# A change to a kernel

A Trainium2 kernel in raw Bass. Each change is traced through the code before it is run; then its result is given, and at the end why.

## The inputs

From the reference program:

~~~python
kernel_name = 'mk_xattn_ffn_d4_seqx_r4_b1e87c'
~~~

The reference program's inputs, by name, type and shape:

~~~text
x: float32 [16, 256, 256]
ctx_1024: float32 [16, 77, 256]
mask_1x1xSxS2_bk0: bool [1, 1, 256, 77]
L0_xattn_Wq: float32 [256, 256]
L0_xattn_bq: float32 [256]
L0_xattn_Wk: float32 [256, 256]
L0_xattn_bk: float32 [256]
L0_xattn_Wv: float32 [256, 256]
L0_xattn_bv: float32 [256]
L0_xattn_Wo: float32 [256, 256]
L0_xattn_bo: float32 [256]
L0_ffn_Wg: float32 [256, 1024]
L0_ffn_bg: float32 [1024]
L0_ffn_Wu: float32 [256, 1024]
L0_ffn_bu: float32 [1024]
L0_ffn_Wd: float32 [1024, 256]
L0_ffn_bd: float32 [256]
L0_ffn_Wq: float32 [256, 512]
L0_ffn_keys: float32 [4, 64, 2, 64]
L0_ffn_down_embed: float32 [1024, 256]
L0_ffn_up_embed: float32 [1024, 256]
L1_xattn_Wq: float32 [256, 256]
L1_xattn_bq: float32 [256]
L1_xattn_Wk: float32 [256, 256]
L1_xattn_bk: float32 [256]
L1_xattn_Wv: float32 [256, 256]
L1_xattn_bv: float32 [256]
L1_ffn_wqkv: float32 [2, 256, 1536]
L1_ffn_q_scale: float32 [2, 64]
L1_ffn_k_scale: float32 [2, 64]
L1_ffn_wo: float32 [2, 512, 256]
L1_ffn_ln_g: float32 [2, 256]
L1_ffn_ln_b: float32 [2, 256]
L1_ffn_w1: float32 [2, 256, 1364]
L1_ffn_b1: float32 [2, 1364]
L1_ffn_w2: float32 [2, 682, 256]
L1_ffn_b2: float32 [2, 256]
L2_xattn_W_q: float32 [256, 256]
L2_xattn_W_k: float32 [256, 256]
L2_xattn_W_v: float32 [256, 256]
L2_xattn_W_o: float32 [256, 256]
L2_ffn_W_fc: float32 [1024, 256]
L2_ffn_ln_w: float32 [1024]
L2_ffn_ln_b: float32 [1024]
L2_ffn_W_proj: float32 [256, 1024]
L3_xattn_wq: float32 [256, 256]
L3_xattn_bq: float32 [256]
L3_xattn_wk: float32 [256, 256]
L3_xattn_bk: float32 [256]
L3_xattn_wv: float32 [256, 256]
L3_xattn_bv: float32 [256]
L3_xattn_wo: float32 [256, 256]
L3_xattn_bo: float32 [256]
L3_ffn_router_w: float32 [8, 256]
L3_ffn_sg: float32 [512, 256]
L3_ffn_su: float32 [512, 256]
L3_ffn_sd: float32 [256, 512]
L3_ffn_eg: float32 [8, 512, 256]
L3_ffn_eu: float32 [8, 512, 256]
L3_ffn_ed: float32 [8, 256, 512]
~~~

## The kernel

This version passes the check below. Parts that the changes do not touch are left out, as marked.

~~~python
import concourse.bass as bass
from concourse import mybir
from contextlib import ExitStack
F32 = mybir.dt.float32
U8 = mybir.dt.uint8
ALU = mybir.AluOpType
ACT = mybir.ActivationFunctionType
AXIS_X = mybir.AxisListType.X
P = 128
D = 256
KD = D // P
NB = 16
TOK = 256
NT = TOK // P
# ... lines 15 to 45 left out
    at, out = 0, {}
# ... lines 47 to 77 left out
class Link:
    def __init__(self, make, name, kinds=("ready",)):
        self.sems = [make(f"{name}_{kind}") for kind in kinds]
        self.ready, self.free = self.sems[0], self.sems[-1]
        self.base, self.uses, self.total = {}, {}, 1
    def plan(self, stage, uses, rounds):
        self.uses[stage] = uses.split()
        self.base[stage] = self.total
        self.total += rounds * len(self.uses[stage])
    def n(self, stage, round_, use=None):
        uses = self.uses[stage]
        return self.base[stage] + round_ * len(uses) + (uses.index(use) if use else 0)
# ... lines 90 to 95 left out
def build(nc, a, out, nb=NB, stages=STAGES):
    with ExitStack() as ctx:
        program(nc, a, out, nb, stages, ctx)
def program(nc, a, out, nb, stages, ctx):
# ... lines 100 to 115 left out
    def view(at, shape, pattern=None, base=arena, parts=P, **sizes):
# ... lines 117 to 119 left out
        v = base[0:parts, at:at + n]
# ... lines 121 to 124 left out
    class Area:
        def __init__(self, at, base=arena):
            self.at, self.base = at, base
        def take(self, *shape, parts=P):
            v = view(self.at, shape, base=self.base, parts=parts)
# ... lines 130 to 133 left out
            assert self.at <= self.base.shape[1], self.at
# ... lines 135 to 142 left out
    def bank(b, n=512, parts=P):
        return psum[0:parts, b, 0:n]
# ... lines 145 to 154 left out
    for s, at in (("L1a", AT_L1A), ("L1b", AT_L1B)):
# ... lines 156 to 168 left out
    B = [Link(sem, f"bank{b}", ("ready", "free")) for b in range(8)]
# ... lines 170 to 182 left out
    def by_turns(*programs):
        live = list(programs)
        while live:
# ... lines 186 to 191 left out
        for _ in pair[1][name + "_head"](eng, 0):
# ... lines 193 to 202 left out
    def plan_uses(s, n, banks, **others):
        for b, uses in banks.items():
            B[b].plan(s, uses, n)
        for name, uses in others.items():
            link(name).plan(s, uses, n)
    FFNS = {}
    zeroed = sem("zeroed")
    def weight_loads(s):
# ... lines 211 to 217 left out
        for n, dst in W[s].items():
# ... lines 219 to 222 left out
            elif n == "keys":
# ... lines 224 to 240 left out
    for s in stages:
        for n, after in LOADED_FOR[s].items():
            k = len([x for x in stages if after and STAGES.index(x) <= STAGES.index(after)])
# ... lines 244 to 252 left out
    class Front:
# ... lines 254 to 275 left out
        def ln_apply(self, dve, s, i, src, use="T"):
# ... lines 277 to 285 left out
        def transpose_h(self, pe, s, i):
            b = self.bank
            pe.wait_ge(b.free, b.n(s, i, "T"))
# ... lines 289 to 294 left out
        def copy_hT(self, act, s, i):
            b = self.bank
            act.wait_ge(b.ready, b.n(s, i, "T") + 1)
            act.activation(self.hT[:].rearrange("p a b -> p (a b)"), bank(self.bank_at), ACT.Copy).then_inc(b.free, 1)
        def need_hT(self, pe, s, i):
            pe.wait_ge(self.bank.free, self.bank.n(s, i, "T") + 1)
# ... lines 301 to 307 left out
    def cross_stream(s, x, area, sm, steps, n, X_of, context_of, done, masks=None):
# ... lines 309 to 313 left out
        c0 = 4 * x
        t, Ob, ahead = (B[c0], B[c0 + 1]), B[c0 + 2], B[c0 + 3]
        Sb = t[0]
        context, contextT, KT = area.take(D, parts=S2), area.take(KD, S2), area.take(KD, S2)
        Kd, V, QT = area.take(H, S2), area.take(H, HD + 1, parts=S2), area.take(KD, TOK)
        at = area.at
        Pj = [area.take(H, S2) for _ in range(NT)]
        O, OT = view(at, (NT, D)), view(at + NT * D, (KD, TOK))
        PT = area.take(H, P, parts=S2)
        nmax, rden = sm.take(NT, H), sm.take(NT, H)
        f.plan(s, n)
        plan_uses(s, n, {c0: "Q S0 S1 t00 t02 t10 t12 OT", c0 + 1: "t01 t03 t11 t13 Y", c0 + 2: "O0 O1",
                               c0 + 3: "T c K V"},
# ... lines 327 to 402 left out
        def pe_values(pe, i, more):
# ... lines 404 to 425 left out
            pe.wait_ge(t[1].free, t[1].n(s, i, "Y"))
# ... lines 427 to 471 left out
        def act_values(act, i, more):
            for j in range(NT):
                for g in range(NG):
                    b = t[g % 2]
                    act.wait_ge(b.ready, b.n(s, i, f"t{j}{g}") + 1)
                    act.activation(PT[:, g * GRP:(g + 1) * GRP, :].rearrange("p a b -> p (a b)"),
                                   bank(c0 + g % 2, parts=S2), ACT.Copy).then_inc(b.free, 1)
# ... lines 479 to 550 left out
        def dve_values(dve, i, more):
# ... lines 552 to 567 left out
            dve.wait_ge(t[1].ready, t[1].n(s, i, "Y") + 1)
            xt = X_of(i).rearrange("p t d -> p (t d)")
            dve.tensor_tensor(xt, bank(c0 + 1), xt, ALU.add).then_inc(t[1].free, 1)
            dve.wait_ge(t[1].free, t[1].n(s, i, "Y") + 1)
# ... lines 572 to 582 left out
    def cross(s, stage, areas, done):
# ... lines 584 to 602 left out
        def sp(sp):
            begin(sp, stage)
            for p in pair:
                p["sync_first"](sp)
            load_weights(sp, stage)
# ... lines 608 to 611 left out
        def pe(pe):
            begin(pe, stage)
# ... lines 614 to 619 left out
        def act(act):
            begin(act, stage)
# ... lines 622 to 625 left out
        def pool(pool):
            begin(pool, stage)
# ... lines 628 to 632 left out
        def dve(dve):
            begin(dve, stage)
# ... lines 635 to 648 left out
    def single(s):
# ... lines 650 to 653 left out
        def stream(x):
# ... lines 655 to 657 left out
            context, contextT, KT = area.take(D, parts=S2), area.take(KD, S2), area.take(KD, S2)
            V, QT = area.take(D, parts=S2), area.take(KD, TOK)
            E, ET = area.take(NT, S2), area.take(NT, P, parts=S2)
            mx, nmax, den, rden = (sm.take(NT) for _ in range(4))
            f.plan(s, nb // 2)
            plan_uses(s, nb // 2, {c0: "Q t", c0 + 1: "c K V", c0 + 2: "S O", c0 + 3: "T"},
                      **{f"context{x}": "c", f"nmax{x}": "S", f"E{x}": "S"})
            context_l, nl, El = link(f"context{x}"), link(f"nmax{x}"), link(f"E{x}")
            def free(eng, k, i, use):
                eng.wait_ge(b[k].free, b[k].n(s, i, use))
            def ready(eng, k, i, use):
                eng.wait_ge(b[k].ready, b[k].n(s, i, use) + 1)
            def taken(eng, k, i, use):
                eng.wait_ge(b[k].free, b[k].n(s, i, use) + 1)
# ... lines 672 to 703 left out
            def pe_tail(pe, i):
                taken(pe, 0, i, "Q")
# ... lines 706 to 718 left out
                taken(pe, 0, i, "t")
                taken(pe, 1, i, "V")
# ... lines 721 to 768 left out
            def dve_tail(dve, i):
# ... lines 770 to 778 left out
                taken(dve, 2, i, "S")
# ... lines 780 to 784 left out
                taken(dve, 2, i, "O")
# ... lines 786 to 830 left out
    def ternary(s):
# ... lines 832 to 841 left out
        def stream(x):
# ... lines 843 to 848 left out
            plan_uses(s, nb // 2, {c0: "f0 c0 Y", c0 + 1: "c1", c0 + 2: "f1 c2", c0 + 3: "T c3"},
# ... lines 850 to 866 left out
            def pe_tail(pe, i):
# ... lines 868 to 879 left out
                pe.wait_ge(b[0].free, b[0].n(s, i, "Y"))
# ... lines 881 to 925 left out
            def dve_tail(dve, i):
# ... lines 927 to 943 left out
                dve.wait_ge(b[0].ready, b[0].n(s, i, "Y") + 1)
                xt = XR[:, i, x].rearrange("p a b -> p (a b)")
                dve.tensor_tensor(xt, bank(c0), xt, ALU.add).then_inc(b[0].free, 1)
                dve.wait_ge(b[0].free, b[0].n(s, i, "Y") + 1)
# ... lines 948 to 998 left out
                steps[0] = step = Steps()
                halves(pair, "dve", dve, i, more)
                dve.wait_ge(dve_steps, step.done)
                dve.sem_clear(dve_steps)
        return dict(tensor=pe, scalar=act, gpsimd=pool, vector=dve)
    FFNS["L2f"] = ternary
    def beside(s, sx, sf, cross, ffn, attended, steps, store=False):
        def alone(name, eng):
            for part in (cross[name + "_first"](eng), cross[name + "_scores"](eng, 0), cross[name + "_values"](eng, 0, True)):
                for _ in part:
                    pass
        def loops(eng):
            if nb > 2:
                with eng.Fori(0, nb - 2) as i:
                    yield i, True, True
            yield nb - 2, True, False
            yield nb - 1, False, False
        def both(name, eng, i, more, further):
            def attention():
                if more:
                    yield from cross[name + "_scores"](eng, i + 1)
                    yield from cross[name + "_values"](eng, i + 1, further)
            by_turns(attention(), ffn[name](eng, i, more))
        def sp(sp):
            begin(sp, s)
            y = out.rearrange("(b t p) d -> b p t d", p=P, t=NT)
            cross["sync_first"](sp)
            load_weights(sp, s)
            cross["sync_next"](sp, 1)
            for i, _, further in loops(sp):
                if further:
                    cross["sync_next"](sp, i + 2)
                if store:
                    sp.wait_ge(updated, number[s] * nb + i + 1)
                    sp.dma_start(y[i], X[:, i]).then_inc(stored, 16)
        def pe(pe):
            begin(pe, s)
            pe.wait_ge(loaded["base"], LOADS["base"])
            pe.wait_ge(made, 1)
            pe.wait_ge(loaded[sx], LOADS[sx])
            alone("pe", pe)
            pe.wait_ge(loaded[sf], LOADS[sf])
            transpose_h(pe, sf, 0)
            for args in loops(pe):
                both("pe", pe, *args)
        def act(act):
            begin(act, s)
            act.wait_ge(loaded["base"], LOADS["base"])
            alone("act", act)
            copy_hT(act, sf, 0)
            for args in loops(act):
                both("act", act, *args)
        def pool(pool):
            begin(pool, s)
            pool.wait_ge(loaded["base"], LOADS["base"])
            pool.wait_ge(made, 1)
            alone("pool", pool)
            ln_power(pool, sf, 0)
            for args in loops(pool):
                both("pool", pool, *args)
        def dve(dve):
            begin(dve, s)
            steps[0] = step = Steps()
            alone("dve", dve)
            dve.wait_ge(attended, 1)
            dve.wait_ge(loaded["rest"], LOADS["rest"])
            ln_stats(dve, sf, 0, step, X[:, 0])
            ln_apply(dve, sf, 0, X[:, 0])
            dve.wait_ge(dve_steps, step.done)
            dve.sem_clear(dve_steps)
            for args in loops(dve):
                steps[0] = step = Steps()
                both("dve", dve, *args)
                dve.wait_ge(dve_steps, step.done)
                dve.sem_clear(dve_steps)
        return dict(sync=sp, tensor=pe, scalar=act, gpsimd=pool, vector=dve)
    def routed(s):
        sx = "L3x"
        NC = FF3 // P
# ... lines 1078 to 1083 stand in the diff
        sorted_h = nc.dram_tensor("L3_sorted", (NS * P, D), F32).ap()
        sorted_y = nc.dram_tensor("L3_sorted_out", (NS * P, D), F32).ap()
        zeros = view(AT_ZERO, (ZEROS // D, D))
        area = Area(WORK_L3)
        at = area.at
        H_all = area.take(NK, D)
        index, index_f = area.take(NK, 8).bitcast(mybir.dt.uint32), area.take(NK, 2)
        gap, tanh, weight = area.take(NK), area.take(NK), area.take(NK, 2)
        place_u = area.take(NK, 2).bitcast(mybir.dt.uint32)
        dead = Area(0, rows)
        gate = [dead.take(2, TOK) for _ in range(2)]
        chosen, places, product, top = dead.take(2, NK, NE), dead.take(NK, NE), dead.take(NK, NE), dead.take(NK, 8)
        dead = Area(CONST_AT["band"][0], consts)
        before = [dead.take(2 * NK, NE) for _ in range(2)]
        sm = Area(0, small)
        starts, begins = sm.take(NS, NE), sm.take(NS)
        count, padded = sm.take(NE), sm.take(NE)
        dead = Area(0, front[0].h[:].rearrange("p a b -> p (a b)"))
        earlier, ones = dead.take(P), dead.take(P)
        weights_at, weights_at_u = dead.take(NS), dead.take(NS).bitcast(mybir.dt.uint32)
        offset = [dead.take(2 * NE) for _ in range(2)]
        mid = Area(AT_L3X)
        hidden = [mid.take(NC, TOK) for _ in range(2)]
        tiles = Area(at)
        slots = [tiles.take(D) for _ in range(HS_RING)]
        slotsT = [tiles.take(KD, P) for _ in range(2)]
# ... lines 1110 to 1116 stand in the diff
            "L3_normed", "L3_gap", "L3_routed", "L3_placed", "L3_scattered"))
        scanned, tanh_made, begins_made = (sem(n) for n in ("L3_scanned", "L3_tanh", "L3_begins"))
        slot_in = [sem(f"L3_slots{r}") for r in range(HS_RING)]
        y_stored = [sem(f"L3_stored{r}") for r in range(Y_RING)]
        pick_in = [sem(f"L3_picked{r}") for r in range(PICK_RING)]
        for x in range(2):
# ... lines 1123 to 1132 stand in the diff
        def ready(eng, b, stage, i, use):
            eng.wait_ge(B[b].ready, B[b].n(stage, i, use) + 1)
        def taken(eng, b, stage, i, use):
# ... lines 1136 to 1141 stand in the diff
            for t in range(0, NS, ZEROS // D):
                n = min(ZEROS // D, NS - t)
                sp.dma_start(sorted_h[t * P:(t + n) * P].rearrange("(t p) d -> p t d", p=P), zeros[:, 0:n, :]).then_inc(zeroed_rows, 16)
            sp.wait_ge(attended, nb)
            for e in range(LAST, NE + 1):
                for dst, src in expert_loads(e):
                    sp.dma_start(dst, src).then_inc(loaded["last"], 16)
# ... lines 1149 to 1156 stand in the diff
                taken(sp, 6, "L3t", 0, f"t{t}")
                sp.dma_start(sorted_y[t * P:(t + 1) * P], y_out[t % Y_RING]).then_inc(y_stored[t % Y_RING], 16)
                if t + HS_RING < NS:
                    ready(sp, 2, "L3t", 0, f"t{t}")
                    load(t + HS_RING)
            y = out.rearrange("(b t p) d -> b p t d", p=P, t=NT)
            for i in range(nb):
                sp.wait_ge(updated, number[s] * nb + i + 1)
                sp.dma_start(y[i], X[:, i]).then_inc(stored, 16)
        def route_pe(pe, i):
            x, c0, r = stream_of(i)
            f = front[x]
            free(pe, c0 + 2, "L3r", r, "T")
            pe.wait_ge(normed, i + 1)
            for k in range(KD):
                for j in range(NT):
                    ins = pe.transpose(psum[:, c0 + 2, k * TOK + j * P:k * TOK + (j + 1) * P], H_all[:, NT * i + j, k * P:(k + 1) * P], ident)
            ins.then_inc(B[c0 + 2].ready, 1)
        def logits_pe(pe, i):
            x, c0, r = stream_of(i)
            taken(pe, c0 + 2, "L3r", r, "T")
            free(pe, c0 + 3, "L3r", r, "logits")
            for j in range(NT):
                for k in range(KD):
                    ins = pe.matmul(psum[:, c0 + 3, j * NE:(j + 1) * NE], front[x].hT[:, k, j * P:(j + 1) * P], router[:, k, :],
                                    start=k == 0, stop=k == KD - 1)
            ins.then_inc(B[c0 + 3].ready, 1)
        def rank_pe(pe):
            pe.wait_ge(scanned, 1)
            free(pe, 3, "L3k", 0, "rank")
            flat = [b[:].rearrange("p a b -> p (a b)") for b in before]
            last = (2 * NK - 1) * NE
            pe.matmul(psum[:, 3, 0:NK * NE], earlier, product.rearrange("p a b -> p (a b)"), start=True, stop=False)
# ... lines 1190 to 1217 stand in the diff
                                    start=m == 0, stop=m == NC - 1)
            ins.then_inc(B[c0 + 3].ready, 1)
        def tile_T(pe, t):
            free(pe, 2, "L3t", 0, f"t{t}")
            pe.wait_ge(slot_in[t % HS_RING], 16 * (t // HS_RING + 1))
            for k in range(KD):
                ins = pe.transpose(psum[:, 2, k * P:(k + 1) * P], slots[t % HS_RING][:, k * P:(k + 1) * P], ident)
            ins.then_inc(B[2].ready, 1)
        def tile_up(pe, t, at, q):
            b = 4 * (t % 2) + q
            free(pe, b, "L3t", 0, f"t{t}")
            if q == 0:
                taken(pe, 2, "L3t", 0, f"t{t}")
            for k in range(KD):
                ins = pe.matmul(bank(b), slotsT[t % 2][:, k, :], arena[:, bass.ds(at + (q * KD + k) * FF3, FF3)],
                                start=k == 0, stop=k == KD - 1)
            ins.then_inc(B[b].ready, 1)
        def tile_turn(pe, t):
            free(pe, 3, "L3t", 0, f"t{t}")
            taken(pe, 4 * (t % 2) + 1, "L3t", 0, f"t{t}")
            for m in range(NC):
                ins = pe.transpose(psum[:, 3, m * P:(m + 1) * P], prod[t % 2][:, m * P:(m + 1) * P], ident)
            ins.then_inc(B[3].ready, 1)
        def tile_down(pe, t, at):
            free(pe, 6, "L3t", 0, f"t{t}")
            taken(pe, 3, "L3t", 0, f"t{t}")
            for m in range(NC):
                ins = pe.matmul(psum[:, 6, 0:D], prodT[t % 2][:, m, :], arena[:, bass.ds(at + 2 * KD * FF3 + m * D, D)],
                                start=m == 0, stop=m == NC - 1)
            ins.then_inc(B[6].ready, 1)
        def pe(pe):
            attention["tensor"](pe)
            pe.wait_ge(loaded["L3f"], LOADS["L3f"])
            route_pe(pe, 0)
            for i in range(nb):
                if i + 1 < nb:
                    route_pe(pe, i + 1)
# ... lines 1255 to 1262 stand in the diff
                    shared_down(pe, i - 1)
            for e in range(EARLY, LAST):
                pe.wait_ge(loaded[f"L3f_expert{e}"], LOADS[f"L3f_expert{e}"])
# ... lines 1266 to 1272 stand in the diff
                tile_up(pe, t, at[t % 2], 0)
                if t:
                    tile_turn(pe, t - 1)
                if t + 1 < NS:
                    tile_T(pe, t + 1)
                tile_up(pe, t, at[t % 2], 1)
                if t:
# ... lines 1280 to 1287 stand in the diff
            attention["scalar"](act)
            for i in range(nb):
# ... lines 1290 to 1312 stand in the diff
                    ready(act, 4 * (t % 2) + 1, "L3t", 0, f"t{t - 2}")
                act.activation(slotsT[t % 2].rearrange("p a b -> p (a b)"), psum[:, 2, 0:KD * P], ACT.Copy).then_inc(B[2].free, 1)
            take_T(0)
            for t in range(NS + 1):
                if t < NS:
                    b = 4 * (t % 2)
                    ready(act, b, "L3t", 0, f"t{t}")
                    if t > 1:
                        taken(act, b + 1, "L3t", 0, f"t{t - 2}")
                    act.activation(silu_g[t % 2], bank(b), ACT.Silu).then_inc(B[b].free, 1)
                if t:
                    ready(act, 3, "L3t", 0, f"t{t - 1}")
                    if t > 2:
                        ready(act, 6, "L3t", 0, f"t{t - 3}")
# ... lines 1327 to 1332 stand in the diff
            pool.iota(begins, [[P, NS]], base=0, channel_multiplier=0, allow_small_or_imprecise_dtypes=True).then_inc(begins_made, 1)
            for i in range(nb):
                x, c0, r = stream_of(i)
                front[x].ln_power(pool, "L3r", r)
            pool.wait_ge(placed, 1)
            pool.wait_ge(zeroed_rows, 16 * -(-NS // (ZEROS // D)))
            for t in range(NK):
                for q in range(2):
                    pool.indirect_dma_start(sorted_h, bass.IndirectOffsetOnAxis(place_u[:, t, q:q + 1], 0), H_all[:, t, :], None).then_inc(sorted_rows, 16)
            for r in range(Y_RING):
                pool.wait_ge(y_stored[r], 16 * len(range(r, NS, Y_RING)))
            for t in range(NK):
                for q in range(2):
                    n = 2 * t + q
                    if n >= PICK_RING:
                        pool.wait_ge(pick_in[n % PICK_RING], 16 * (n // PICK_RING))
                    pool.indirect_dma_start(picked[:, t, q, :], None, sorted_y, bass.IndirectOffsetOnAxis(place_u[:, t, q:q + 1], 0)).then_inc(pick_in[n % PICK_RING], 16)
        def route_dve(dve, step):
            stats = lambda i: front[i % 2].ln_stats(dve, "L3r", i // 2, step, X[:, i])
            stats(0)
            for i in range(nb):
                x, c0, r = stream_of(i)
                f = front[x]
                if i + 1 < nb:
                    stats(i + 1)
                dve.wait_ge(f.rstd_l.ready, f.rstd_l.n("L3r", r) + 1)
                for j in range(NT):
                    ins = dve.tensor_scalar(H_all[:, NT * i + j, :], X[:, i, j, :], f.moments[:, j, 0:1], f.rstd[:, j:j + 1],
                                            ALU.subtract, ALU.mult)
                ins.then_inc(normed, 1)
                if i:
                    choose(dve, i - 1, step)
            choose(dve, nb - 1, step)
        def choose(dve, i, step):
            x, c0, r = stream_of(i)
            dve.wait_ge(dve_steps, step.done)
            ready(dve, c0 + 3, "L3r", r, "logits")
            dve.memset(pad[:, 6:7], 0.0).then_inc(dve_steps, step.one())
            for j in range(NT):
                dve.max(top[:, NT * i + j, :], psum[:, c0 + 3, j * NE:(j + 1) * NE]).then_inc(dve_steps, step.one())
            dve.wait_ge(dve_steps, step.done)
            dve.memset(pad[:, 6:7], 0.0).then_inc(dve_steps, step.one())
            for j in range(NT):
                ins = dve.max_index(index[:, NT * i + j, :], top[:, NT * i + j, :], psum[:, c0 + 3, j * NE:(j + 1) * NE])
            ins.then_inc(B[c0 + 3].free, 1)
        def place_dve(dve, step):
            def then(ins):
                ins.then_inc(dve_steps, step.one())
            def settle():
                dve.wait_ge(dve_steps, step.done)
            for x in range(2):
                taken(dve, 4 * x + 3, "L3r", nb // 2 - 1, "logits")
            dve.tensor_tensor(gap, top[:, :, 0], top[:, :, 1], ALU.subtract).then_inc(turned, 1)
            then(dve.tensor_copy(index_f, index[:, :, 0:2]))
            for b in before:
                then(dve.memset(b[:, 0:NK, :], 0.0))
            then(dve.memset(ones, 1.0))
            then(dve.tensor_scalar(earlier, const("causal"), 0.0, None, ALU.is_lt))
            for o in offset:
                then(dve.memset(o[:, 0:NE], 0.0))
            settle()
            for q in range(2):
                then(dve.tensor_tensor(chosen[:, q], const("iota").unsqueeze(1).broadcast_to([P, NK, NE]),
                                       index_f[:, :, q].unsqueeze(2).broadcast_to([P, NK, NE]), ALU.is_equal))
            settle()
            then(dve.tensor_tensor(product, chosen[:, 0], chosen[:, 1], ALU.add))
            settle()
            then(dve.tensor_copy(before[0][:, NK:2 * NK, :], product))
            settle()
            n, k = 1, 0
            while n < NK:
                ins = dve.tensor_tensor(before[1 - k][:, NK:2 * NK, :], before[k][:, NK:2 * NK, :], before[k][:, NK - n:2 * NK - n, :], ALU.add)
                n, k = 2 * n, 1 - k
                then(ins)
                settle()
            assert k == 1
            dve.memset(pad[:, 6:7], 0.0).then_inc(scanned, 1)
            ready(dve, 3, "L3k", 0, "rank")
            dve.wait_ge(begins_made, 1)
            then(dve.tensor_copy(count, psum[:, 3, NK * NE:(NK + 1) * NE]))
            settle()
            used = product.rearrange("p a b -> p (a b)").rearrange("p (a b) -> p a b", b=NK)
            then(dve.tensor_tensor(used, begins[:, 0:NK].unsqueeze(1).broadcast_to([P, NE, NK]), count.unsqueeze(2).broadcast_to([P, NE, NK]), ALU.is_lt))
            settle()
            then(dve.tensor_reduce(padded, used, AXIS_X, ALU.add))
            settle()
            then(dve.tensor_scalar(offset[0][:, NE:2 * NE], padded, float(P), None, ALU.mult))
            settle()
            n, k = 1, 0
            while n < NE:
                then(dve.tensor_tensor(offset[1 - k][:, NE:2 * NE], offset[k][:, NE:2 * NE], offset[k][:, NE - n:2 * NE - n], ALU.add))
                n, k = 2 * n, 1 - k
                settle()
            first = offset[k][:, NE - 1:2 * NE - 1]
            dve.tensor_tensor(places, psum[:, 3, 0:NK * NE].rearrange("p (a b) -> p a b", b=NE),
                              first.unsqueeze(1).broadcast_to([P, NK, NE]), ALU.add).then_inc(B[3].free, 1)
            then(dve.tensor_tensor(starts, first.unsqueeze(1).broadcast_to([P, NS, NE]), begins.unsqueeze(2).broadcast_to([P, NS, NE]), ALU.is_le))
            settle()
            taken(dve, 3, "L3k", 0, "rank")
            place_f = index_f
            for q in range(2):
                then(dve.tensor_tensor(product, chosen[:, q], places, ALU.mult))
                settle()
                then(dve.tensor_reduce(place_f[:, :, q], product, AXIS_X, ALU.add))
                settle()
            dve.tensor_copy(place_u, place_f).then_inc(placed, 1)
            then(dve.tensor_reduce(weights_at, starts, AXIS_X, ALU.add))
            settle()
            then(dve.tensor_scalar(weights_at, weights_at, float(EXPERT_W), None, ALU.mult))
            settle()
            dve.tensor_copy(weights_at_u, weights_at).then_inc(routed_n, 1)
            dve.wait_ge(tanh_made, 1)
            then(dve.tensor_scalar(weight[:, :, 0], tanh, 0.5, 0.5, ALU.mult, ALU.add))
# ... lines 1446 to 1461 stand in the diff
            ready(dve, 6, "L3t", 0, f"t{t}")
            if t >= Y_RING:
                dve.wait_ge(y_stored[t % Y_RING], 16 * (t // Y_RING))
            dve.tensor_copy(y_out[t % Y_RING], psum[:, 6, 0:D]).then_inc(B[6].free, 1)
        def dve(dve):
            dve.wait_ge(updated, number[s] * nb)
            dve.memset(zeros, 0.0).then_inc(zero_made, 1)
            attention["vector"](dve)
            step = Steps()
# ... lines 1471 to 1481 stand in the diff
                ready(dve, b + 1, "L3t", 0, f"t{t}")
                if t > 1:
                    ready(dve, 3, "L3t", 0, f"t{t - 2}")
                dve.tensor_tensor(prod[t % 2], bank(b + 1), silu_g[t % 2], ALU.mult).then_inc(B[b + 1].free, 1)
                if t:
# ... lines 1487 to 1494 stand in the diff
                        n = 2 * k + q
                        dve.wait_ge(pick_in[n % PICK_RING], 16 * (n // PICK_RING + 1))
                        ins = dve.scalar_tensor_tensor(X[:, i, j, :], picked[:, k, q, :], weight[:, k, q:q + 1], X[:, i, j, :], ALU.mult, ALU.add)
                        if q == 0:
                            ins.then_inc(dve_steps, step.one())
# ... lines 1500 to 1505 stand in the diff
        sx, sf = "L0x", "L0f"
        wt = W[sf]
        NC = FF0 // P
        area = Area(WORK1)
        sm = Area(0, small)
        steps = [Steps()]
        attended = sem("attended_L0")
        cross = cross_stream(sx, 0, area, sm, steps, nb, lambda i: X[:, i], lambda i: a["ctx"][i], attended)
        qT, sims = area.take(4, TOK), area.take(NT, 2, PH, NKEYS)
        below = Area(AT_L1A)
        S = [below.take(PROWS, NKEYS) for _ in range(PH)]
        at = below.at
        E = [below.take(NEXP) for _ in range(2)]
        CT = view(at, (NEXP // P, TOK))
        assert below.at <= AT_L1A + L1F_W
        G = [area.take(NEXP) for _ in range(NT)]
        C = [area.take(NEXP) for _ in range(NT)]
        hid = area.take(NC, TOK)
        sg = [area.take(TOK) for _ in range(2)]
        tx, ty, top = sm.take(PH, TOPK), sm.take(PH, TOPK), sm.take(PH, TOPK)
        grid = sm.take(PH, TOPK, TOPK)
        thr, ntop = sm.take(NT, PH), sm.take(NT, PH)
        shifted, e8 = sm.take(NT, PH, TOPK), sm.take(NT, PH, TOPK)
        z, rz, left = sm.take(NT, PH), sm.take(NT, PH), sm.take(NT, 2)
        heads = " ".join(f"{j}{h}" for j in range(NT) for h in range(PH))
        BANK = {0: 7, 1: 4, 2: 5, 3: 5, 4: 7, 5: 4, 6: 5, 7: 7}
        KEY_BANK = (7, 4)
        DOWN_BANKS = ((4, 5), (7, 4))
        TURN_BANKS = ((5, 7), (4, 5))
        whole.plan(sf, nb)
        plan_uses(sf, nb, {4: "q m1 s1 m5 w0 w1 c1", 5: "q m2 m3 m6 w0 c0 c1", 6: "Y", 7: "T m0 s0 m4 m7 w1 c0"},
                  gates=" ".join(f"m{m}" for m in range(NC)), shifted="t0 t1", e8="t0 t1", S=heads, exps=heads,
                  picked=heads, G=heads, C="t0 t1")
        gates_l, shifted_l, e8_l, S_l, E_l, picked_l, G_l, C_l = (link(n) for n in (
            "gates", "shifted", "e8", "S", "exps", "picked", "G", "C"))
        def pe_ffn(pe, i, more):
            def free(b, use):
                pe.wait_ge(B[b].free, B[b].n(sf, i, use))
            def taken(b, use):
                pe.wait_ge(B[b].free, B[b].n(sf, i, use) + 1)
            def gate_up(m):
                b = BANK[m]
                free(b, f"m{m}")
                for q, n in enumerate(("wg", "wu")):
                    for k in range(KD):
                        ins = pe.matmul(psum[:, b, q * TOK:(q + 1) * TOK], wt[n][:, k, m * P:(m + 1) * P], hT[:, k, :],
                                        start=k == 0, stop=k == KD - 1)
                ins.then_inc(B[b].ready, 1)
            def with_keys(j):
                b = KEY_BANK[j]
                for q in (4, 5):
                    taken(q, "q")
                free(b, f"s{j}")
                for c in range(4):
                    ins = pe.matmul(psum[:, b, c * P:(c + 1) * P], qT[:, c, j * P:(j + 1) * P], wt["keys"][:, c, :],
                                    start=True, stop=True)
                ins.then_inc(B[b].ready, 1)
            def with_down(j):
                for m, b in enumerate(DOWN_BANKS[j]):
                    free(b, f"w{j}")
                    for k in range(KD):
                        ins = pe.matmul(bank(b), hT[:, k, j * P:(j + 1) * P], wt["down"][:, k, m * 512:(m + 1) * 512],
                                        start=k == 0, stop=k == KD - 1)
                    ins.then_inc(B[b].ready, 1)
            need_hT(pe, sf, i)
            for b in (4, 5):
                free(b, "q")
                for x in range(2):
                    c = 2 * (b - 4) + x
                    for k in range(KD):
                        ins = pe.matmul(psum[:, b, x * TOK:(x + 1) * TOK], wt["wq"][:, k, c * P:(c + 1) * P], hT[:, k, :],
                                        start=k == 0, stop=k == KD - 1)
                ins.then_inc(B[b].ready, 1)
            gate_up(0)
            yield
            gate_up(1)
            gate_up(2)
            with_keys(0)
# ... lines 1584 to 1595 left out
            free(6, "Y")
            for m in (5, 6, 7):
                taken(BANK[m], f"m{m}")
            for j in range(NT):
# ... lines 1600 to 1609 left out
                for q, b in enumerate(TURN_BANKS[j]):
                    taken(b, f"c{j}")
# ... lines 1612 to 1748 left out
        def combine(dve, i, j, step):
            for b in DOWN_BANKS[j]:
                dve.wait_ge(B[b].free, B[b].n(sf, i, f"w{j}") + 1)
            dve.wait_ge(dve_steps, step.done)
            dve.tensor_tensor(C[j], C[j], G[j], ALU.mult).then_inc(C_l.ready, 1)
        def dve_ffn(dve, i, more):
# ... lines 1755 to 1779 left out
            combine(dve, i, 0, step)
            combine(dve, i, 1, step)
# ... lines 1782 to 1797 left out
    def local(s):
# ... lines 1799 to 1812 left out
        def stream(x):
# ... lines 1814 to 1821 left out
            assert mlp.at <= area.at
# ... lines 1823 to 1836 left out
            plan_uses(s, nb // 2, {
# ... lines 1838 to 1840 left out
                c0 + 3: both_layers("T tk0 tk1 S1 p1 p4 Y g1 g3 g5")},
# ... lines 1842 to 1846 left out
            def free(eng, k, i, use):
                eng.wait_ge(b[k].free, b[k].n(s, i, use))
            def ready(eng, k, i, use):
                eng.wait_ge(b[k].ready, b[k].n(s, i, use) + 1)
            def taken(eng, k, i, use):
                eng.wait_ge(b[k].free, b[k].n(s, i, use) + 1)
            def pe_head(pe, i, l):
                wt, L = W["L1" + l], l
                yield
                free(pe, 3, i, "T" + L)
# ... lines 1857 to 1862 left out
                taken(pe, 3, i, "T" + L)
# ... lines 1864 to 1916 left out
                for g in (0, 1):
                    taken(pe, GROUP_BANK[g], i, f"p{g}{L}")
# ... lines 1919 to 1926 left out
                for g in (3, 4, 5):
                    taken(pe, GROUP_BANK[g], i, f"p{g}{L}")
# ... lines 1929 to 1934 left out
                for j in range(NT):
                    taken(pe, 0, i, f"O{j}{L}")
# ... lines 1937 to 1941 left out
            def pe_tail(pe, i, l):
                wt, L = W["L1" + l], l
                free(pe, 3, i, "Y" + L)
                for j in range(NT):
                    taken(pe, 1 + j, i, f"o{j}{L}")
# ... lines 1947 to 1967 left out
                taken(pe, 1, i, "hf" + L)
# ... lines 1969 to 1979 left out
                for c in (2, 3):
                    taken(pe, c, i, f"g{c + 2}{L}")
# ... lines 1982 to 1988 left out
            def act_head(act, i, l):
                L = l
                yield
                ready(act, 3, i, "T" + L)
# ... lines 1993 to 1995 left out
                for j in range(NT):
# ... lines 1997 to 2001 left out
                    for c in range(2):
                        taken(act, c, i, f"{'qk'[c]}{j}{L}")
# ... lines 2004 to 2049 left out
            def pool_head(pool, i, l):
# ... lines 2051 to 2056 left out
                for j in range(NT):
                    pool.wait_ge(ssq_l.ready, ssq_l.n(s, i, f"{j}{L}") + 1)
                    pool.tensor_tensor(rn[:, j, :], ssq[:, j, :], minus_half[:, 0:2 * WH], ALU.pow).then_inc(rn_l.ready, 1)
                    for c in range(2):
                        taken(pool, c, i, f"{'qk'[c]}{j}{L}")
                        n = "qk"[c]
                        for a_, b_ in ((slice(0, HALF), slice(HALF, WD)), (slice(HALF, WD), slice(0, HALF))):
                            ins = pool.tensor_tensor(other[j][:, c, :, a_], qk[j][:, c, :, b_],
                                                     sin["ab".index(l)][n][:, j, a_].unsqueeze(1).broadcast_to([P, WH, HALF]), ALU.mult)
# ... lines 2066 to 2076 left out
            def dve_head(dve, i, l):
# ... lines 2078 to 2084 left out
                def turn(j):
# ... lines 2086 to 2089 left out
                    for c, n in enumerate("qk"):
                        dve.tensor_tensor(turned[j][:, c], qk[j][:, c],
                                          cos["ab".index(l)][n][:, j].unsqueeze(1).broadcast_to([P, WH, WD]), ALU.mult).then_inc(dve_steps, step.one())
# ... lines 2093 to 2109 left out
                for j in range(NT):
# ... lines 2111 to 2121 left out
                    for c, _ in held:
                        taken(dve, c, i, f"S{j}{L}")
# ... lines 2124 to 2135 left out
            def dve_tail(dve, i, l):
                L, name, step = l, "L1" + l, steps[0]
                zf, hf = z1.rearrange("p a b -> p (a b)"), h[:].rearrange("p a b -> p (a b)")
                ready(dve, 3, i, "Y" + L)
                dve.tensor_tensor(zf, bank(c0 + 3), hf, ALU.add).then_inc(b[3].free, 1)
                taken(dve, 3, i, "Y" + L)
# ... lines 2142 to 2145 left out
                taken(dve, 0, i, "sh" + L)
# ... lines 2147 to 2160 left out
                for m in range(NHC):
                    M, c = chunk(m), 2 + m % 2
                    ready(dve, c, i, f"g{m}{L}")
                    taken(dve, c - 2, i, f"g{m}{L}")
# ... lines 2165 to 2171 left out
                taken(dve, 0, i, "Y2" + L)
# ... lines 2173 to 2246 left out
    MAKE = dict(L1x=single, L2x=masked_cross)
    for f in ("L0", "L1f", "L2f", "L3"):
        MAKE[f] = FFNS[f] if f in FFNS else None
    parts = [MAKE[s](s) for s in stages]
    block = ctx.enter_context(nc.Block())
    @block.sync
    def _(sp):
# ... lines 2254 to 2263 left out
        for s, part in zip(stages, parts):
# ... lines 2265 to 2274 left out
    def _(pool):
        pool.memset(W["L0f"]["keys"], 0.0).then_inc(zeroed, 1)
        for part in parts:
            part["gpsimd"](pool)
    @block.scalar
    def _(act):
# ... lines 2281 to 2283 left out
        for part in parts:
            part["scalar"](act)
    @block.tensor
    def _(pe):
        for part in parts:
            part["tensor"](pe)
    @block.vector
    def _(dve):
# ... lines 2292 to 2295 left out
        for part in parts:
            part["vector"](dve)
def layout(inputs):
# ... lines 2299 to 2307 left out
    for n in "qkv":
        a[f"L1x_w{n}"] = g[f"L1_xattn_W{n}"].T
    a["L0f_wg"], a["L0f_wu"], a["L0f_wd"], a["L0f_wq"] = (g[f"L0_ffn_{n}"] for n in ("Wg", "Wu", "Wd", "Wq"))
    a["L0f_keys"] = g["L0_ffn_keys"].transpose(2, 0, 3, 1).reshape(4, P, NKEYS)
    a["L0f_down"], a["L0f_up"] = g["L0_ffn_down_embed"].T, g["L0_ffn_up_embed"]
# ... lines 2313 to 2315 left out
    a["L2f_fc"], a["L2f_proj"] = g["L2_ffn_W_fc"].T, g["L2_ffn_W_proj"].T
    a["L3f_router"] = g["L3_ffn_router_w"].T
# ... lines 2318 to 2320 left out
    def column(v, k):
        return np.concatenate([v, np.zeros(k * P - v.size, v.dtype)]).reshape(k, P).T
# ... lines 2323 to 2370 left out
~~~

## The check

Each version is built for the chip and then run in the instruction-level simulator with its race detector on. The run must end, and the outputs must be finite and agree with the reference within bounds. A version can fail by a data race, a semaphore race, a deadlock, NaN or inf, wrong values, a read of memory that it has not written, or a refusal by the build. The simulator fills memory that was never written with NaN and refuses most reads of bytes that still belong to an earlier tile.

## Change 1, to the kernel above

~~~diff
--- before.py
+++ after.py
@@ -1078,6 +1078,7 @@
         NK = nb * NT
         NS = (2 * nb * TOK + NE * (P - 1)) // P
         HS_RING, Y_RING, PICK_RING = 4, 3, 8
+        SPLIT = nb - nb // 3
         attended = sem("attended_L3")
         attention = cross(sx, s, (Area(WORK_L3), Area(SIDE_L3)), attended)
         shared_w = W["L3f"][0]
@@ -1110,7 +1111,7 @@
         silu_g, prod = [tiles.take(FF3) for _ in range(2)], [tiles.take(FF3) for _ in range(2)]
         prodT = [tiles.take(NC, P) for _ in range(2)]
         y_out = [tiles.take(D) for _ in range(Y_RING)]
-        assert tiles.at <= at + NK * D
+        assert tiles.at <= at + SPLIT * NT * D
         picked = view(AT_EXPERT + EXPERT_W, (NK, 2, D))
         zeroed_rows, zero_made = sem("zeroed_rows"), sem("zero_made")
         normed, turned, routed_n, placed, sorted_rows = (sem(n) for n in (
@@ -1123,10 +1124,15 @@
             front[x].plan("L3r", nb // 2)
         plan_uses("L3r", nb // 2, {2: "T", 6: "T", 3: "logits", 7: "logits"})
         plan_uses("L3k", 1, {3: "rank"})
-        plan_uses("L3s", nb // 2, {0: "m0 m2", 4: "m0 m2", 1: "m1 m3", 5: "m1 m3", 2: "T", 6: "T", 3: "Y", 7: "Y"},
-                  gate0="m0 m1 m2 m3", gate1="m0 m1 m2 m3")
+        parts = {"L3s": range(SPLIT), "L3u": range(SPLIT, nb)}
+        def plan_shared(stage):
+            for x in range(2):
+                n = len([i for i in parts[stage] if i % 2 == x])
+                plan_uses(stage, n, {4 * x: "m0 m2", 4 * x + 1: "m1 m3", 4 * x + 2: "T", 4 * x + 3: "Y"}, **{f"gate{x}": "m0 m1 m2 m3"})
+        plan_shared("L3s")
         even, odd, every = (" ".join(f"t{t}" for t in r) for r in (range(0, NS, 2), range(1, NS, 2), range(NS)))
         plan_uses("L3t", 1, {0: even, 4: odd, 1: even, 5: odd, 2: every, 3: every, 6: every})
+        plan_shared("L3u")
         gate_l = link("gate0"), link("gate1")
         def free(eng, b, stage, i, use):
             eng.wait_ge(B[b].free, B[b].n(stage, i, use))
@@ -1136,6 +1142,11 @@
             eng.wait_ge(B[b].free, B[b].n(stage, i, use) + 1)
         def stream_of(i):
             return i % 2, 4 * (i % 2), i // 2
+        def part_of(i):
+            stage = "L3s" if i < SPLIT else "L3u"
+            return i % 2, 4 * (i % 2), stage, [k for k in parts[stage] if k % 2 == i % 2].index(i)
+        def last_of(stage, x):
+            return len([k for k in parts[stage] if k % 2 == x]) - 1
         def sp(sp):
             attention["sync"](sp)
             sp.wait_ge(zero_made, 1)
@@ -1149,8 +1160,8 @@
             def load(t):
                 sp.dma_start(slots[t % HS_RING], sorted_h[t * P:(t + 1) * P]).then_inc(slot_in[t % HS_RING], 16)
             sp.wait_ge(sorted_rows, 16 * 2 * NK)
-            ready(sp, 2, "L3s", nb // 2 - 1, "T")
-            ready(sp, 6, "L3s", nb // 2 - 1, "T")
+            ready(sp, 2, "L3s", last_of("L3s", 0), "T")
+            ready(sp, 6, "L3s", last_of("L3s", 1), "T")
             for t in range(HS_RING):
                 load(t)
             for t in range(NS):
@@ -1190,28 +1201,28 @@
             pe.matmul(psum[:, 3, 0:NK * NE], ones, flat[1][:, (NK - 1) * NE:last], start=False, stop=True)
             pe.matmul(psum[:, 3, NK * NE:(NK + 1) * NE], ones, flat[1][:, last:last + NE], start=True, stop=True).then_inc(B[3].ready, 1)
         def shared_T(pe, i):
-            x, c0, r = stream_of(i)
-            free(pe, c0 + 2, "L3s", r, "T")
+            x, c0, stage, r = part_of(i)
+            free(pe, c0 + 2, stage, r, "T")
             for k in range(KD):
                 for j in range(NT):
                     ins = pe.transpose(psum[:, c0 + 2, k * TOK + j * P:k * TOK + (j + 1) * P], H_all[:, NT * i + j, k * P:(k + 1) * P], ident)
             ins.then_inc(B[c0 + 2].ready, 1)
         def shared_up(pe, i):
-            x, c0, r = stream_of(i)
-            taken(pe, c0 + 2, "L3s", r, "T")
+            x, c0, stage, r = part_of(i)
+            taken(pe, c0 + 2, stage, r, "T")
             for m in range(NC):
                 b = c0 + m % 2
-                free(pe, b, "L3s", r, f"m{m}")
+                free(pe, b, stage, r, f"m{m}")
                 for q, n in enumerate("gu"):
                     for k in range(KD):
                         ins = pe.matmul(psum[:, b, q * TOK:(q + 1) * TOK], shared_w[n][:, k, m * P:(m + 1) * P], front[x].hT[:, k, :],
                                         start=k == 0, stop=k == KD - 1)
                 ins.then_inc(B[b].ready, 1)
         def shared_down(pe, i):
-            x, c0, r = stream_of(i)
-            free(pe, c0 + 3, "L3s", r, "Y")
+            x, c0, stage, r = part_of(i)
+            free(pe, c0 + 3, stage, r, "Y")
             for m in (NC - 2, NC - 1):
-                taken(pe, c0 + m % 2, "L3s", r, f"m{m}")
+                taken(pe, c0 + m % 2, stage, r, f"m{m}")
             for j in range(NT):
                 for m in range(NC):
                     ins = pe.matmul(psum[:, c0 + 3, j * D:(j + 1) * D], hidden[x][:, m, j * P:(j + 1) * P], shared_w["d"][:, m, :],
@@ -1255,8 +1266,8 @@
                 logits_pe(pe, i)
             shared_T(pe, 0)
             rank_pe(pe)
-            for i in range(nb):
-                if i + 1 < nb:
+            for i in range(SPLIT):
+                if i + 1 < SPLIT:
                     shared_T(pe, i + 1)
                 shared_up(pe, i)
                 if i:
@@ -1266,7 +1277,7 @@
             pe.wait_ge(loaded["last"], 16 * 3 * (NE + 1 - LAST))
             pe.wait_ge(routed_n, 1)
             tile_T(pe, 0)
-            shared_down(pe, nb - 1)
+            shared_down(pe, SPLIT - 1)
             at = [None, None]
             for t in range(NS):
                 at[t % 2] = pe.value_load(weights_at_u[0:1, t:t + 1], min_val=EXPERT_W, max_val=NE * EXPERT_W)
@@ -1280,8 +1291,16 @@
                     tile_down(pe, t - 1, at[(t - 1) % 2])
             tile_turn(pe, NS - 1)
             tile_down(pe, NS - 1, at[(NS - 1) % 2])
-        def copy_T(act, stage, i):
-            x, c0, r = stream_of(i)
+            shared_T(pe, SPLIT)
+            for i in range(SPLIT, nb):
+                if i + 1 < nb:
+                    shared_T(pe, i + 1)
+                shared_up(pe, i)
+                if i > SPLIT:
+                    shared_down(pe, i - 1)
+            shared_down(pe, nb - 1)
+        def copy_T(act, stage, i, r):
+            x, c0, _ = stream_of(i)
             ready(act, c0 + 2, stage, r, "T")
             act.activation(front[x].hT[:].rearrange("p a b -> p (a b)"), bank(c0 + 2), ACT.Copy).then_inc(B[c0 + 2].free, 1)
         def act(act):
@@ -1290,23 +1309,25 @@
                 if i > 1:
                     x, c0, r = stream_of(i - 2)
                     ready(act, c0 + 3, "L3r", r, "logits")
-                copy_T(act, "L3r", i)
+                copy_T(act, "L3r", i, i // 2)
             act.wait_ge(turned, 1)
             act.activation(tanh, gap, ACT.Tanh, scale=0.5).then_inc(tanh_made, 1)
-            for i in range(nb):
-                x, c0, r = stream_of(i)
+            def shared_act(i):
+                x, c0, stage, r = part_of(i)
                 if i < 2:
                     ready(act, c0 + 3, "L3r", nb // 2 - 1, "logits")
-                else:
+                elif r:
                     for m in (NC - 2, NC - 1):
-                        ready(act, c0 + m % 2, "L3s", r - 1, f"m{m}")
-                copy_T(act, "L3s", i)
+                        ready(act, c0 + m % 2, stage, r - 1, f"m{m}")
+                copy_T(act, stage, i, r)
                 for m in range(NC):
                     b = c0 + m % 2
-                    ready(act, b, "L3s", r, f"m{m}")
+                    ready(act, b, stage, r, f"m{m}")
                     if m > 1:
-                        taken(act, b, "L3s", r, f"m{m - 2}")
+                        taken(act, b, stage, r, f"m{m - 2}")
                     act.activation(gate[x][:, m % 2, :], psum[:, b, 0:TOK], ACT.Silu).then_inc(gate_l[x].ready, 1)
+            for i in range(SPLIT):
+                shared_act(i)
             def take_T(t):
                 ready(act, 2, "L3t", 0, f"t{t}")
                 if t > 1:
@@ -1327,6 +1348,8 @@
                     act.activation(prodT[(t - 1) % 2].rearrange("p a b -> p (a b)"), bank(3), ACT.Copy).then_inc(B[3].free, 1)
                 if t + 1 < NS:
                     take_T(t + 1)
+            for i in range(SPLIT, nb):
+                shared_act(i)
         def pool(pool):
             attention["gpsimd"](pool)
             pool.wait_ge(attended, nb)
@@ -1446,16 +1469,16 @@
             then(dve.tensor_scalar(weight[:, :, 1], tanh, -0.5, 0.5, ALU.mult, ALU.add))
             settle()
         def shared_hidden(dve, i):
-            x, c0, r = stream_of(i)
+            x, c0, stage, r = part_of(i)
             for m in range(NC):
                 b = c0 + m % 2
-                dve.wait_ge(gate_l[x].ready, gate_l[x].n("L3s", r, f"m{m}") + 1)
+                dve.wait_ge(gate_l[x].ready, gate_l[x].n(stage, r, f"m{m}") + 1)
                 if m == 0 and r:
-                    ready(dve, c0 + 3, "L3s", r - 1, "Y")
+                    ready(dve, c0 + 3, stage, r - 1, "Y")
                 dve.tensor_tensor(hidden[x][:, m, :], psum[:, b, TOK:2 * TOK], gate[x][:, m % 2, :], ALU.mult).then_inc(B[b].free, 1)
         def shared_add(dve, i):
-            x, c0, r = stream_of(i)
-            ready(dve, c0 + 3, "L3s", r, "Y")
+            x, c0, stage, r = part_of(i)
+            ready(dve, c0 + 3, stage, r, "Y")
             flat = X[:, i].rearrange("p a b -> p (a b)")
             dve.tensor_tensor(flat, bank(c0 + 3), flat, ALU.add).then_inc(B[c0 + 3].free, 1)
         def take_y(dve, t):
@@ -1471,11 +1494,11 @@
             dve.wait_ge(attended, nb)
             route_dve(dve, step)
             place_dve(dve, step)
-            for i in range(nb):
+            for i in range(SPLIT):
                 shared_hidden(dve, i)
                 if i:
                     shared_add(dve, i - 1)
-            shared_add(dve, nb - 1)
+            shared_add(dve, SPLIT - 1)
             for t in range(NS):
                 b = 4 * (t % 2)
                 taken(dve, b, "L3t", 0, f"t{t}")
@@ -1487,8 +1510,11 @@
                     take_y(dve, t - 1)
             take_y(dve, NS - 1)
             for x in range(2):
-                taken(dve, 4 * x + 3, "L3s", nb // 2 - 1, "Y")
-            for i in range(nb):
+                taken(dve, 4 * x + 3, "L3s", last_of("L3s", x), "Y")
+            def combine(i):
+                if i >= SPLIT:
+                    x, c0, stage, r = part_of(i)
+                    taken(dve, c0 + 3, stage, r, "Y")
                 for q in range(2):
                     for j in range(NT):
                         k = NT * i + j
@@ -1500,6 +1526,17 @@
                     if q == 0:
                         dve.wait_ge(dve_steps, step.done)
                 ins.then_inc(updated, 1)
+            combined = 0
+            for i in range(SPLIT, nb):
+                shared_hidden(dve, i)
+                if i > SPLIT:
+                    shared_add(dve, i - 1)
+                while combined < min(SPLIT, 2 * (i - SPLIT + 1)):
+                    combine(combined)
+                    combined += 1
+            shared_add(dve, nb - 1)
+            for i in range(combined, nb):
+                combine(i)
         return dict(sync=sp, tensor=pe, scalar=act, gpsimd=pool, vector=dve)
     FFNS["L3"] = routed
     def memory(s):
~~~

### Trace

1. Hunks in order.
- `SPLIT = nb - nb // 3`: with nb=16 this is 11.
- The tile-area assert bound drops from `NK * D` to `SPLIT * NT * D`.
- Plans: "L3s" covers items 0..10, a new "L3u" covers 11..15 and is planned after "L3t". Banks 0..7 and gate0/gate1 are touched.
- New `part_of` and `last_of`; `sp` waits on the last "L3s" T of banks 2 and 6.
- `shared_T/up/down` take their stage from `part_of`. PE runs 11 items, then the tiles, then 5 items.
- `copy_T` gains `r`; ACT gets `shared_act` before and after the tiles.
- DVE: `shared_hidden/add` take a stage, `combine(i)` becomes a function, and items 11..15 interleave with the combines.

2. Space. FF3 = NC*P, and the uses m0..m3 give NC=4, so FF3=512. `tiles` holds slots 4*256=1024, slotsT 2*256=512, silu_g and prod 4*512=2048, prodT 2*512=1024 and y_out 3*256=768. The sum is 5376 words. The bound is 11*2*256=5632, so the assert holds with 256 words (1 KiB) to spare. `H_all` row 22, the first row item 11 reads, starts at word 5632. The tile buffers cover rows 0..20 only.

3. Are low `H_all` rows overwritten before their last read? Scatter reads end at `sp.wait_ge(sorted_rows, 16 * 2 * NK)`. PE reads for items 0..10 end with T of item 10 (bank 2, round 5) and item 9 (bank 6, round 4). Even items 0,2,..,10 give `last_of`=5 and odd items 1,..,9 give 4, so both `ready` waits name the right rounds. ACT writes slotsT only after bank 2's "L3t" t0 is ready, and PE issued that after `slot_in`. The Trainium skill's TensorE page says matmuls complete in program order, so the older transposes are behind that signal.

4. Counts. "L3u" even items are 12,14 (n=2) and odd items 11,13,15 (n=3). `part_of(11)` gives x=1, round 0; `part_of(12)` x=0, round 0; `part_of(15)` x=1, round 2. Bank order in the plan is L3s, L3t, L3u, which matches PE order: `shared_down(pe, 10)`, bank 3, precedes the first `tile_turn`, bank 3. Bank 7 has no L3t uses and goes from L3s round 4 (item 9) to L3u round 0. Gate links receive 4 increments per item, 24+8 for x=0 and 20+12 for x=1, in the planned order.

5. The last item before the tiles now uses stream 0 instead of stream 1. Does that collide? `tile_T(0)` waits for free of bank 2 after ACT's copy of T(10). `tile_up(0, q=0)` uses bank 0 after the frees of item 10's m2 by DVE. `shared_down(10)` writes bank 3. The first `tile_turn` waits `free(pe, 3, "L3t", 0, "t0")`, which needs `shared_add(10)`. DVE performs `shared_add(dve, SPLIT - 1)` before its tile loop, and PE has issued down(10) before tile_up(0). There is no cycle.

6. Entry into L3u on PE. T(11) waits for bank 6, whose last free comes from `take_y(NS-1)`. T(12) waits for bank 2, freed by ACT's last `take_T`. up(11) waits for ACT's copy, then for banks 4 and 5, whose L3t frees come from ACT Silu and DVE prod. Each bank's old reader is behind the free wait, so no two engines meet there.

7. ACT overwriting hT in round 0 of L3u: `elif r:` skips the explicit wait. Can PE still be reading hT of item 9 or 10? The earlier `shared_act(9)` and `shared_act(10)` each waited on `ready(act, b, stage, r, f"m{m}")` for all four m, so those reads have finished. Gate slots: m0 of item 11 is written after bank 4 is ready, which follows PE's free wait through L3t back to DVE's m2 read in item 9. For items 13 and 15, `r` is 1 and 2 and the wait is on the same stage.

8. DVE overwriting hidden: `if m == 0 and r` skips the wait at round 0. hidden[1] was last read by down(9) and hidden[0] by down(10). DVE itself passed `ready(... "Y")` in adds 9 and 10 before the tiles. At item 13 it waits for Y of item 11; PE issues down(11) inside trip 12, before up(13).

9. Progress in the tail. PE trip 11: T(12), up(11). Trip 12: T(13), up(12), down(11). DVE: hidden(11), combine 0,1, hidden(12), add(11), combine 2,3, hidden(13). up(12) m2 needs hidden(12) m0, which does not wait for down(12). Last trip: hidden(15), add(14), combines to 10; then PE's down(15), add(15), combines 10..15. Pool's gathers wait only on `y_stored` and their own `pick_in`, so combines cannot block them.

10. What is live while the gathers write `picked`? This overlap is new: shared_w, hidden, hT, gate and upper `H_all` were all dead then. `picked` takes 32*2*256=16384 words from `AT_EXPERT + EXPERT_W`. EXPERT_W is 2*KD*FF3 + NC*D = 3072, as `tile_up/down` address it. `value_load` uses `min_val=EXPERT_W`, so routed experts are slots 1..NE and shared `W["L3f"][0]` is slot 0, below `picked`.
`dve.max` fills 8 values out of NE, so NE is taken as at least 8: slots 1..8 span 24576 words and `picked` stays inside them. The layout constants are left out, so hidden needs another argument. The passing version writes hidden, hT and `H_all` after attention, before tiles read experts, with no wait on `loaded["last"]`. Overlap with an expert slot would have corrupted or raced it. They therefore lie outside the expert slots and outside `picked`. Gate is in `rows`.

11. Combine and store. Items 0..10 are covered by `taken(... last_of("L3s", x), "Y")`. Items 11..15 wait for their own Y free in `combine`, so X is complete. Combines run 0,1,...,15, and `updated` rises in the order `sp` expects. The q=0 results are waited on with `step.done`, and the inserted shared work does not increment `dve_steps`. Output DMA of X[:, i] starts after its combine; later adds touch other i. `pick_in` thresholds keep n in order.

12. Names: the local `parts` dict shadows nothing used inside `routed`, and the `parts=P` keyword of `view` is separate. The new calls use existing instruction shapes, so operand rules are unchanged.

13. Weighing: no fault was found. The riskiest new access is the gather into `picked` while PE reads shared_w and DVE writes hidden. It is closed by `picked = view(AT_EXPERT + EXPERT_W, ...)`, with the expert-slot argument standing in for the unseen layout. The forecast is that the version passes.

Verdict before the run: it passes the check (chance of passing: 88 in 100).

### Result

The version passed the check. It also gave the right result on a Trainium2 chip.

## Why change 1 passed

A near version deadlocked:

~~~text
DeadlockException: Deadlock detected!
simulate(): machine quiescent with 16 timeline(s) still parked — deadlock:
  Core 0: ACT waits for PE, PE waits for ACT.
  The program has branches, so an instruction said to be still to come may never run.
  Core 0: ACT is stuck at I-4427 (Activation, kernel.py:1305): bank6_ready (Sem131) is 340 and must be >= 342. PE I-15566 (Matmult, kernel.py:1208) would add 1, but comes 3 instructions after I-15563, where PE is stuck; 3 more instructions would add to it.
  Core 0: PE is stuck at I-15563 (Matmult, kernel.py:1208): bank6_free (Sem132) is 340 and must be >= 341. ACT I-4427 (Activation, kernel.py:1305) would add 1, but ACT is stuck at it; 3 more instr
~~~

From that version to this one:

~~~diff
--- before.py
+++ after.py
@@ -1291,6 +1291,6 @@
                     tile_down(pe, t - 1, at[(t - 1) % 2])
             tile_turn(pe, NS - 1)
+            tile_down(pe, NS - 1, at[(NS - 1) % 2])
             shared_T(pe, SPLIT)
-            tile_down(pe, NS - 1, at[(NS - 1) % 2])
             for i in range(SPLIT, nb):
                 if i + 1 < nb:
~~~

The easiest place to break it is where PE goes from the tiles back to the shared work. Item 11 is odd, so `part_of` gives c0 = 4 and its transposes use bank 6. `tile_down` writes that same bank for every tile. "L3u" is planned after "L3t", so `free(pe, c0 + 2, stage, r, "T")` passes only when every tile's bank 6 use has been freed. The last free comes from `take_y(dve, NS - 1)`, which first needs `tile_down(pe, NS - 1, ...)` to raise ready. In this version that call stands before `shared_T(pe, SPLIT)`.

The near version has the two calls swapped. PE stops at the first of four transposes (I-15563) with bank6_free at 340, needing 341. The missing 1 is the last tile's. The `tile_down` that leads to it lies behind the stuck instruction on PE's in-order stream. ACT, in `copy_T`, needs bank6_ready at 342: one increment from that `tile_down`, one from the last transpose (I-15566). The message names only the transpose and says more would follow.

The rule comes from the code: PE's order on a bank must be the order in which `plan_uses` numbers its uses. The message confirms it.

The trace in hindsight. The forecast was right. Step 6 decided it: T(11) waits for bank 6, "whose last free comes from `take_y(NS-1)`". With step 4's plan order this is the dependence the near version breaks, though step 6 does not spell out that `tile_down(NS-1)` must be issued first. Step 10 rested on left-out layout constants and on a guess that NE is at least 8. The pass settles that the gathers into `picked` met no detected conflict in the simulator, and the chip run gave the right result. It does not establish the value of NE.

To carry over. When work on a semaphore-counted PSUM bank is split around another stage, check at each border that the engine issues its uses of every shared bank in the order the plan numbers them. A use issued early waits for a free that only its own later instruction can lead to.
